# A change to a kernel

A Trainium2 kernel in raw Bass. Each change is traced through the code before it is run; then its result is given, and at the end why.

## The inputs

From the reference program:

~~~python
kernel_name = 'mk_macaron_d1_jaxref_r8_ae3ad2'
~~~

The reference program's inputs, by name, type and shape:

~~~text
L0_attn_x: float32 [4, 1024, 256]
L0_attn_Wq_sem: float32 [128, 256]
L0_attn_Wk_sem: float32 [128, 256]
L0_attn_Wq_geo: float32 [128, 256]
L0_attn_Wk_geo: float32 [128, 256]
L0_attn_Wv: float32 [256, 256]
L0_attn_Wo: float32 [256, 256]
L0_ffn_proj1: float32 [1024, 256]
L0_ffn_proj1_bias: float32 [1024]
L0_ffn_proj2: float32 [256, 1024]
L0_ffn_proj2_bias: float32 [256]
L0_ffn_gate_w: float32 [256, 8]
~~~

## The kernel

This version passes the check below. Parts that the changes do not touch are left out, as marked.

~~~python
from contextlib import ExitStack
import numpy as np
import concourse.bass as bass
from concourse import mybir
F32 = mybir.dt.float32
F32R = mybir.dt.float32r
BF16 = mybir.dt.bfloat16
ALU = mybir.AluOpType
ACT = mybir.ActivationFunctionType
AX = mybir.AxisListType
P = 128
B, S, D, HID, H = 4, 1024, 256, 1024, 16
DQ, DV = 16, 16
CH = 512
NCH = B * S // CH
CPB = S // CH
TT = CH // P
KT = D // P
MT = HID // P
GH = 4
HG = H // GH
NG = B * HG
QT = S // P
NPART = 3
Q_BLOCKS = (0, 0, 1, 1, 0, 2)
K_BLOCKS = (0, 1, 0, 1, 2, 0)
NB = len(Q_BLOCKS)
ROWS = NB * DQ
ROWS_M = ROWS + NPART
VW = 32
EPS = 1e-5
SCALE = 0.25
NEG = -3.0e38
RING = 3
PASSES = ((0, 0), (1, 0), (0, 1))
UNITS = [(c, j) for c in range(2) for j in range(4 * (c + 1))]
# ... lines 37 to 49 left out
ITEMS = score_items()
NI = len(ITEMS)
FIRST_HALF = sum(i < 4 for i, *_ in ITEMS)
STREAM = [("S", k) for k in range(NI)]
STREAM.insert(FIRST_HALF + 4, ("T0", 0))
STREAM.insert(3, ("T1", 0))
NS = len(STREAM)
BANKS = 3
assert NS % BANKS == RING % BANKS + 1
def spread_stream():
# ... lines 60 to 64 left out
    total, done, steps, x = sum(columns), 0, [], 0
# ... lines 66 to 73 left out
class Programs:
    def __init__(self, sync, gpsimd, scalar, vector, tensor, **signals):
        self.sync, self.gpsimd, self.scalar, self.vector, self.tensor = sync, gpsimd, scalar, vector, tensor
        self.signals = signals
# ... lines 78 to 80 left out
def hold(eng, sem, value, passed):
    if not isinstance(value, int) or value > 0:
        eng.wait_ge(sem, value)
        eng.sem_inc(passed, 1)
def macaron(nc, x, w1t, w2t, wqkt, wvt, wot, b1, b2, cos, sin, out):
    ctx = ExitStack()
    with ctx:
        sem = lambda name: ctx.enter_context(nc.semaphore(name))
        sb = lambda c, name, shape, dt=F32: c.enter_context(nc.sbuf_tensor(name, shape, dt))
        ps = lambda c, name, shape, dt=F32: c.enter_context(nc.psum_tensor(name, shape, dt))
        q_parts_d = nc.dram_tensor("q_parts_d", (B, NPART, H * DQ, S), BF16).ap()
        k_parts_d = nc.dram_tensor("k_parts_d", (B, NPART, H * DQ, S), BF16).ap()
        o_d = nc.dram_tensor("o_d", (NG * GH * VW, S), F32).ap()
        x1 = sb(ctx, "x1", [P, NCH * TT, D])
        v_all = sb(ctx, "v_all", [P, B, HG, CPB, TT, GH * DV])
        w1 = sb(ctx, "w1", [P, 2, KT, HID], F32R)
        w2 = sb(ctx, "w2", [P, 2, MT, D], F32R)
        wo = sb(ctx, "wo", [P, 2, KT, D], F32R)
        b1_sb = sb(ctx, "b1_sb", [P, MT])
# ... lines 100 to 170 stand in the diff
    ve_ready = [sem(f"ve_ready{n}") for n in range(2)]
    rstd_ready = [sem(f"rstd_ready{n}") for n in range(2)]
    xn_ready = [sem(f"xn_ready{n}") for n in range(2)]
    xt_ps_ready = [sem(f"xt_ps_ready{n}") for n in range(2)]
    xt_hi = [sem(f"xt_hi{n}") for n in range(2)]
    xt_lo = [sem(f"xt_lo{n}") for n in range(2)]
    base_ready, hid_done, gelu_done, h_hi, h_lo = (sem(n) for n in ("base_ready", "hid_done", "gelu_done", "h_hi", "h_lo"))
    y_done, x1_ready = sem("y_done"), sem("x1_ready")
    qkv_done, v_evac, rope_step = sem("qkv_done"), sem("v_evac"), sem("rope_step")
    part0, res_ready, part1, part2 = (sem(n) for n in ("part0", "res_ready", "part1", "part2"))
    stored = [sem(f"stored{n}") for n in range(4)]
    dve_passed, pool_passed = sem("a_dve_passed"), sem("a_pool_passed")
# ... lines 183 to 192 stand in the diff
            sp.dma_start(x_in[:], x_v[bass.ds(t, 1)].rearrange("o p a d -> (o p) a d")).then_inc(x_loaded, 16)
        def store(s):
            for i in range(4):
                dst = (q_parts_d, k_parts_d)[i // 2].rearrange("b n (c j) q -> b j c n q", j=4)
                sp.wait_ge(part2, 4 * s + i + 1)
                for jj in range(2):
                    d = dst[bass.ds(s // CPB, 1), 2 * (i % 2) + jj, :, :, bass.ds((s % CPB) * CH, CH)]
                    sp.dma_start(d.rearrange("o c n q -> (o c) n q"),
                                 parts[64 * jj:64 * jj + 64, i]).then_inc(stored[i], 16)
        for i in range(4):
            sp.sem_inc(stored[i], 32)
        load(0)
        for n, (src, _, _, _) in enumerate(weights):
            sp.dma_start(stage[n][:], src.rearrange("(k p) n -> p k n", p=P)).then_inc(w_loaded[n], 16)
            if n == 0:
                for dst, src in small:
                    sp.dma_start(dst, src).then_inc(small_loaded, 16)
        load(1)
# ... lines 211 to 222 stand in the diff
            pool.wait_ge(ve_ready[n], t + 1)
            nc.gpsimd.tensor_tensor(rstd[:, n], rstd[:, n], neg_half[:], ALU.pow).then_inc(rstd_ready[n], 1)
        def residual_base(t):
            hold(pool, x_loaded, 16 * (t + 1), pool_passed)
            for a in range(TT):
                nc.gpsimd.tensor_tensor(x1[:, bass.ds(TT * t + a, 1), :].rearrange("p o d -> p (o d)"),
                                        x_in[:, a], hb2[:], ALU.add).then_inc(base_ready, 1)
        nc.gpsimd.memset(ident[:], 0.0).then_inc(consts, 1)
        nc.gpsimd.memset(neg_half[:], -0.5).then_inc(consts, 1)
        pool.wait_ge(consts, 2)
        nc.gpsimd.affine_select(out=ident[:], in_=ident[:], compare_op=ALU.not_equal, fill=1.0,
                                base=0, pattern=[[-1, P]], channel_multiplier=1).then_inc(consts, 1)
# ... lines 235 to 240 stand in the diff
        with pool.Fori(1, NCH - 1) as t:
# ... lines 242 to 250 stand in the diff
            nc.scalar.activation(g[:, m % NGB], hid_ps[:, m % 2], ACT.Gelu, bias=b1_sb[:, m:m + 1]).then_inc(gelu_done, 1)
        def upper(t, m):
            act.wait_ge(gelu_done, MT * t + m + 1)
            nc.scalar.activation(h[:, 0, m], g[:, m % NGB], ACT.Copy).then_inc(h_hi, 1)
        def gelus(t, ms):
            for m in ms:
                hidden(t, m)
# ... lines 258 to 264 left out
        def qkv_parts(s):
            for i in range(4):
                act.wait_ge(stored[i], 32 * (s + 1))
                if i % 2 == 0:
                    act.wait_ge(qkv_done, 6 * s + i + 1)
                    src = qkv_ps[:, i % 2]
                else:
                    act.wait_ge(rope_step, 8 * s + 4 * (i // 2) + 4)
                    src = rot[:]
                nc.scalar.activation(parts[:, i, 0], src, ACT.Copy).then_inc(part0, 1)
                act.wait_ge(res_ready, 4 * s + i + 1)
                nc.scalar.activation(parts[:, i, 1], res[:, i % 2], ACT.Copy).then_inc(part1, 1)
            for n in range(2):
                act.wait_ge(qkv_done, 6 * s + 5 + n)
                dst = v_all[:, bass.ds(s // CPB, 1), :, bass.ds(s % CPB, 1), 2 * n:2 * n + 2, :]
                nc.scalar.activation(dst.rearrange("p o g e a c -> p (o g) (e a) c"),
                                     qkv_ps[:, n].rearrange("p (a g c) -> p g a c", a=2, g=HG),
                                     ACT.Copy).then_inc(v_evac, 1)
        def body(t, first=False, last=False):
            gelus(t, range(0, MT // 2))
            if not first:
                xt_upper(1, t - 1)
            gelus(t, range(MT // 2, MT))
            if not last:
                xt_upper(0, t + 1)
            if not first:
                qkv_parts(t - 1)
# ... lines 292 to 294 left out
        act.sem_inc(v_evac, 2)
        act.wait_ge(small_loaded, 16 * len(small))
        nc.scalar.activation(hb2[:], hb2[:], ACT.Copy, scale=0.5).then_inc(hb2_ready, 1)
        weight_upper(0)
        xt_upper(0, 0)
        for n in range(1, len(weights)):
            weight_upper(n)
        act.wait_ge(w_lo, 2)
        body(0, first=True)
        with act.Fori(1, NCH - 1) as t:
            body(t)
# ... lines 306 to 313 stand in the diff
            hold(dve, xn_ready[n], TT * t, dve_passed)
            if n:
                hold(dve, x1_ready, TT * (t + 1), dve_passed)
            else:
                hold(dve, x_loaded, 16 * (t + 1), dve_passed)
            for a in range(TT):
                nc.vector.bn_stats(stats[:, n, a], src_of(n, t, a)).then_inc(stats_done[n], 1)
            for a in range(TT):
                hold(dve, stats_done[n], TT * t + a + 1, dve_passed)
# ... lines 323 to 332 left out
        def h_lower(t, ms):
            for m in ms:
                dve.wait_ge(h_hi, MT * t + m + 1)
                nc.vector.tensor_tensor(h[:, 1, m], g[:, m % NGB], h[:, 0, m].bitcast(F32),
                                        ALU.subtract).then_inc(h_lo, 1)
        def xt_lower(n, t):
            for k in range(KT):
                dve.wait_ge(xt_hi[n], KT * t + k + 1)
                nc.vector.tensor_tensor(xt[n][:, 1, k], tr_ps[:, k], xt[n][:, 0, k].bitcast(F32),
                                        ALU.subtract).then_inc(xt_lo[n], 1)
        def part_two(s, i):
# ... lines 344 to 351 stand in the diff
                    step = 8 * s + 4 * (i // 2)
                    if i == 3:
                        dve.wait_ge(part2, 4 * s + 2)
                    nc.vector.tensor_tensor(rot[:], qkv_ps[:, 1], cos_sb[:, at], ALU.mult).then_inc(rope_step, 1)
                    nc.vector.tensor_tensor(res[0:64, 1], qkv_ps[64:128, 1], sin_sb[64:128, at], ALU.mult).then_inc(rope_step, 1)
                    nc.vector.tensor_tensor(res[64:128, 1], qkv_ps[0:64, 1], sin_sb[0:64, at], ALU.mult).then_inc(rope_step, 1)
                    dve.wait_ge(rope_step, step + 3)
                    nc.vector.tensor_tensor(rot[:], rot[:], res[:, 1], ALU.add).then_inc(rope_step, 1)
                dve.wait_ge(part0, 4 * s + i + 1)
                src = rot[:] if i % 2 else qkv_ps[:, 0]
# ... lines 362 to 375 left out
        def body(t, first=False, last=False):
            h_lower(t, range(0, MT // 2))
            if not last:
                ln_stats(0, t + 1)
            if not first:
                xt_lower(1, t - 1)
            if not last:
                ln_apply(0, t + 1)
            h_lower(t, range(MT // 2, MT))
            if not last:
                xt_lower(0, t + 1)
            if not first:
# ... lines 388 to 393 stand in the diff
            nc.vector.tensor_tensor(weights[n][1][:, 1], stage[n][:], weights[n][1][:, 0].bitcast(F32),
                                    ALU.subtract).then_inc(w_lo, 1)
        ln_stats(0, 0)
        ln_apply(0, 0)
        weight_lower(0)
        xt_lower(0, 0)
        for n in range(1, len(weights)):
            weight_lower(n)
        dve.wait_ge(w_lo, len(weights))
        dve.wait_ge(small_loaded, 16 * len(small))
        body(0, first=True)
# ... lines 405 to 414 stand in the diff
                wait(pe, xt_lo[1], KT * (t - 1))
            else:
                wait(pe, xt_lo[0], KT * (t + 2) if not isinstance(t, int) else KT * min(t + 2, NCH))
            for k in range(KT):
                for a in range(TT):
                    last = nc.tensor.transpose(tr_ps[:, k, P * a:P * (a + 1)], xn[:, a, P * k:P * (k + 1)], ident[:])
                last.then_inc(xt_ps_ready[n], 1)
        def ffn_up(t, ms):
            pe.wait_ge(xt_lo[0], KT * (t + 1))
            for m in ms:
                wait(pe, gelu_done, MT * t + m - 1)
                for k in range(KT):
                    last = mm3(nc, hid_ps[:, m % 2], lambda p: w1[:, p, k, P * m:P * (m + 1)],
                               lambda p: xt[0][:, p, k], None, k, KT)
                last.then_inc(hid_done, 1)
        def ffn_down(t, a):
# ... lines 431 to 434 left out
            for k in range(MT):
                if a == 0:
                    pe.wait_ge(h_lo, MT * t + k + 1)
                last = mm3(nc, y_ps[:, a // 2, (a % 2) * D:(a % 2 + 1) * D],
                           lambda p: h[:, p, k, P * a:P * (a + 1)], lambda p: w2[:, p, k], None, k, MT)
            last.then_inc(y_done, 1)
        def qk(s, m):
            if m == 0:
                pe.wait_ge(xt_lo[1], KT * (s + 1))
            if m < 2:
                pe.wait_ge(v_evac, 2 * s + m + 1)
            else:
                pe.wait_ge(res_ready, 4 * s + m - 1)
            for k in range(KT):
                last = mm3(nc, qkv_ps[:, m % 2], lambda p: wqk[:, p, k, P * m:P * (m + 1)],
                           lambda p: xt[1][:, p, k], None, k, KT)
            last.then_inc(qkv_done, 1)
        def values(s, n):
            pe.wait_ge(res_ready, 4 * s + 3 + n)
            for a in range(2):
                for k in range(KT):
                    tile = 2 * n + a
                    last = mm3(nc, qkv_ps[:, n, a * D:(a + 1) * D],
                               lambda p: xt[1][:, p, k, P * tile:P * (tile + 1)],
                               lambda p: wv[:, p, k], None, k, KT)
            last.then_inc(qkv_done, 1)
        def body(t, first=False, last=False):
# ... lines 462 to 467 left out
            for a in range(TT):
                if not first:
# ... lines 470 to 472 left out
                    elif a < 3:
                        qk(t - 1, a + 1)
                    else:
                        values(t - 1, 0)
                ffn_down(t, a)
            if not first:
                values(t - 1, 1)
        pe.wait_ge(consts, 3)
        transposes(0, 0)
        pe.wait_ge(w_lo, 1)
        body(0, first=True)
# ... lines 484 to 495 stand in the diff
        q_st.append(sb(ctx, f"q_st{n}", [P, 2, GH, CH], BF16))
        k_st.append(sb(ctx, f"k_st{n}", [P, GH, S], BF16))
# ... lines 498 to 511 stand in the diff
    pv_ps = ps(ctx, "pv_ps", [P, CH])
    loaded = [sem(f"stack_loaded{n}") for n in range(RING)]
    consts, ones_rows, va_ready = sem("b_consts"), sem("ones_rows"), sem("va_ready")
    s_done, max_done, nmax1_ready = sem("s_done"), sem("max_done"), sem("nmax1_ready")
    nt_done, n_row_ready, split_step = sem("nt_done"), sem("n_row_ready"), sem("split_step")
    m_rows = [sem(f"m_rows{n}") for n in range(2)]
# ... lines 518 to 524 stand in the diff
    o_v = o_d.rearrange("(g p) q -> g p q", p=P)
    v_v = v_all[:].rearrange("p b g c a w -> p (b g) (c a) w")
    def groups(eng, body):
        body(0, 0)
        with eng.Fori(0, (NG - 1) // RING - 1) as i:
            for r in range(1, RING + 1):
                body(RING * i + r, r % RING)
        for g in range(NG - RING, NG):
# ... lines 533 to 539 stand in the diff
                src = ks_v[bass.ds(g // HG, 1), K_BLOCKS[n], bass.ds(g % HG, 1)]
                sp.dma_start(k_st[r][rows], src.rearrange("o e r h q -> (o e r) h q")).then_inc(loaded[r], 16)
                for half in range(2):
                    src = qs_v[bass.ds(g // HG, 1), Q_BLOCKS[n], bass.ds(g % HG, 1), :, :, CH * half:CH * (half + 1)]
                    sp.dma_start(q_st[r][rows, half], src.rearrange("o e r h q -> (o e r) h q")).then_inc(loaded[r], 16)
        def max_rows(half, g, r):
            sp.wait_ge(n_row_ready, 2 * g + half + 1)
            sp.dma_start(q_st[r][ROWS:ROWS_M, half].rearrange("p h (t q) -> p (h t) q", q=P),
                         n_row[half][:]).then_inc(m_rows[half], 16)
        def store(c, g):
# ... lines 550 to 556 stand in the diff
                load(g + 2, (r + 2) % RING)
            if isinstance(g, int) and g in steps:
                sp.wait_ge(st_done, 2 * NU * g + 1)
                steps[g]()
            if not isinstance(g, int) or g + 1 < NG:
# ... lines 562 to 586 stand in the diff
                                  ).then_inc(va_ready, 1)
        def split(half, g):
            k = 2 * g + half
            wait(pool, nt_done, k - 1)
            if half == 0:
                hold(pool, max_done, NI * g + FIRST_HALF, pool_passed)
            else:
                hold(pool, nmax1_ready, g + 1, pool_passed)
            nc.gpsimd.tensor_copy(n_part[half][:, 0], nmax[half][:]).then_inc(split_step, 1)
            pool.wait_ge(split_step, 4 * k + 1)
            nc.gpsimd.tensor_tensor(n_res[half][:], nmax[half][:], n_part[half][:, 0], ALU.subtract).then_inc(split_step, 1)
            hold(pool, split_step, 4 * k + 2, pool_passed)
            nc.gpsimd.tensor_copy(n_part[half][:, 1], n_res[half][:]).then_inc(split_step, 1)
            pool.wait_ge(split_step, 4 * k + 3)
            nc.gpsimd.tensor_tensor(n_part[half][:, 2], n_res[half][:], n_part[half][:, 1], ALU.subtract).then_inc(split_step, 1)
        def body(g, r):
            split(1, g)
# ... lines 604 to 615 stand in the diff
            bank = (r + STREAM.index(("S", k))) % BANKS
            src = s_ps[:, bank, 0:w * len(heads)].rearrange("p (h k) -> p h k", k=w)
            h0, h1 = heads[0], heads[-1] + 1
            if i < 4:
# ... lines 620 to 635 stand in the diff
            act.wait_ge(nt_done, 2 * g + half + 1)
            wait(act, m_rows[half], 16 * g)
            nc.scalar.activation(n_row[half][:], s_ps[0:NPART * GH * 4, bank, 0:P], ACT.Copy).then_inc(n_row_ready, 1)
        def exps(g, u, r):
            _, w = unit_span(*UNITS[u])
            for hp in range(2):
                act.wait_ge(st_done, 2 * (NU * g + u) + hp + 1)
                if hp == 0:
                    wait(act, pv_done, NU * g + u - RING + 1)
                nc.scalar.activation(probs[u % RING][:, 2 * hp:2 * hp + 2, 0:w], st_ps[hp][:, :, 0:w], ACT.Exp,
# ... lines 646 to 655 left out
        def body(g, r):
            for u in range(NU):
                exps(g, u, r)
                if is_last(g) and u in steps:
                    steps[u]()
                if u == 4:
                    evacuate(0, g)
                if u == 0 and not (isinstance(g, int) and g == 0):
                    evacuate(1, g - 1)
            if is_last(g):
# ... lines 666 to 672 stand in the diff
            y = x - BANKS
            g, y = (g, y) if y >= 0 else (g - 1, y + NS)
            kind, k = STREAM[y]
            if isinstance(g, int) and (g < 0 or (g == 0 and kind == "T1")):
                return
            if kind == "S":
                pe.wait_ge(max_done, NI * g + k + 1)
            elif kind == "T0":
                pe.wait_ge(n_row_ready, 2 * g + 1)
            else:
                pe.wait_ge(n_row_ready, 2 * (g - 1) + 2)
        def stream(g, x, r):
# ... lines 685 to 687 left out
            if kind == "S":
                _, _, heads, k0, w = ITEMS[k]
                i = ITEMS[k][0]
                for n, hd in enumerate(heads):
                    o = s_ps[:, bank, n * w:(n + 1) * w]
                    diagonal = k0 + w == P * (i + 1)
                    last = nc.tensor.matmul(o, q_st[r][0:ROWS, i // 4, hd, P * (i % 4):P * (i % 4 + 1)],
                                            k_st[r][0:ROWS, hd, k0:k0 + w], start=True, stop=not diagonal)
                    if diagonal:
                        last = nc.tensor.matmul(o[:, w - P:w], ident_bf[:], mask_bf[:], start=False, stop=True)
# ... lines 698 to 703 left out
        def scores(g, u, hp, r):
# ... lines 705 to 709 left out
            for n in range(2):
                hd = 2 * hp + n
                last = nc.tensor.matmul(st_ps[hp][:, n, 0:w], k_st[r][0:ROWS_M, hd, P * j:P * (j + 1)],
                                        q_st[r][0:ROWS_M, c, hd, q0 - CH * c:q0 - CH * c + w],
                                        start=True, stop=u not in DIAG)
                if u in DIAG:
                    last = nc.tensor.matmul(st_ps[hp][:, n, 0:P], ident_bf[:], mask_t_bf[:], start=False, stop=True)
            last.then_inc(st_done, 1)
        def sums(g, u, r):
            c, j = UNITS[u]
            q0, w = unit_span(c, j)
            pe.wait_ge(exp_done, 2 * (NU * g + u) + 2)
            if j == 0:
                wait(pe, o_ready, 2 * g + c)
                if c == 0:
                    pe.wait_ge(va_ready, g + 1)
            for hd in range(GH):
                last = nc.tensor.matmul(pv_ps[VW * hd:VW * (hd + 1), q0 - CH * c:q0 - CH * c + w],
# ... lines 728 to 734 stand in the diff
                    if x == 0 and not is_last(g):
                        pe.wait_ge(loaded[nxt], PER_LOAD * ((g + 1) // RING + 1))
                    if not is_last(g) or STREAM[x][0] == "T1":
                        stream(g + 1, x, nxt)
            for u in range(NU):
                scores(g, u, 0, r)
# ... lines 741 to 743 left out
                if u:
                    sums(g, u - 1, r)
                elif not (isinstance(g, int) and g == 0):
                    sums(g - 1, NU - 1, (r - 1) % RING)
                stream_step(u, 2)
                if is_last(g) and u in steps:
# ... lines 750 to 764 stand in the diff
    sem = lambda name: sems.enter_context(nc.semaphore(name))
    h = sb(ctx, "c_h", [P, 2, MT, CH], F32R)
    NGB = 4
    g = sb(ctx, "c_g", [P, NGB, CH])
    y = sb(ctx, "c_y", [P, TT, D])
    num = sb(ctx, "num", [P, KT, CH])
# ... lines 771 to 773 left out
    xn = sb(ctx, "c_xn", [P, TT, D])
    att_p = sb(ctx, "att_p", [P, 2, KT, CH], F32R)
    xt = sb(ctx, "c_xt", [P, 2, KT, CH], F32R)
# ... lines 777 to 783 left out
    tr_ps = ps(ctx, "c_tr_ps", [P, KT, CH])
    o_loaded, rden_ready, att_ready, att_hi, att_lo, wo_done, x2_ready = (
        sem(n) for n in ("o_loaded", "rden_ready", "att_ready", "att_hi", "att_lo", "wo_done", "x2_ready"))
    stats_done, mean_ready, ve_ready, rstd_ready, xn_ready = (
        sem(n) for n in ("c_stats_done", "c_mean_ready", "c_ve_ready", "c_rstd_ready", "c_xn_ready"))
    xt_ps_ready, xt_hi, xt_lo, base_ready = (sem(n) for n in ("c_xt_ps_ready", "c_xt_hi", "c_xt_lo", "c_base_ready"))
    hid_done, gelu_done, h_hi, h_lo = (sem(n) for n in ("c_hid_done", "c_gelu_done", "c_h_hi", "c_h_lo"))
    y_done, y_ready, y_stored = sem("c_y_done"), sem("c_y_ready"), sem("c_y_stored")
    dve_passed, pool_passed = sem("c_dve_passed"), sem("c_pool_passed")
    o_v = o_d.rearrange("(b k e s r) q -> b k s e r q", b=B, k=KT, s=2, r=DV)
    out_v = out.rearrange("(n a p) d -> n p a d", a=TT, p=P)
    def sync(sp):
        def load(t):
            wait(sp, att_ready, t)
            for k in range(KT):
                for s, dst in ((0, num), (1, den)):
                    src = o_v[bass.ds(t // CPB, 1), k, s, :, :, bass.ds((t % CPB) * CH, CH)]
                    sp.dma_start(dst[:, k, :], src.rearrange("o e r q -> (o e) r q")).then_inc(o_loaded, 16)
        def store(t):
            sp.wait_ge(y_ready, TT * (t + 1))
            sp.dma_start(out_v[bass.ds(t, 1)].rearrange("o p a d -> (o p) a d"), y[:]).then_inc(y_stored, 16)
        def early(t):
            sp.wait_ge(b.signals["o_stored"][t], 16 * HG)
            load(t)
        def main():
            load(2)
            store(0)
            with sp.Fori(1, NCH - 2) as t:
                load(t + 2)
                store(t)
            store(NCH - 2)
            store(NCH - 1)
            sp.wait_ge(y_stored, 16 * NCH)
        return {NG - 2: lambda: early(0), NG - 1: lambda: early(1)}, main
    def gpsimd(pool):
        def norm(t):
            hold(pool, mean_ready, TT * (t + 1), pool_passed)
            nc.gpsimd.tensor_scalar(ve[:], mv[:, :, 1], EPS, None, ALU.add).then_inc(ve_ready, 1)
            pool.wait_ge(ve_ready, t + 1)
            nc.gpsimd.tensor_tensor(rstd[:], ve[:], neg_half[:], ALU.pow).then_inc(rstd_ready, 1)
        def residual_base(t):
            hold(pool, xn_ready, TT * (t + 1), pool_passed)
            for a in range(TT):
                place = x1[:, bass.ds(TT * t + a, 1), :].rearrange("p o d -> p (o d)")
                nc.gpsimd.tensor_tensor(place, place, hb2[:], ALU.add).then_inc(base_ready, 1)
        norm(0)
        residual_base(0)
        norm(1)
        residual_base(1)
        with pool.Fori(1, NCH - 1) as t:
            norm(t + 1)
            residual_base(t + 1)
# ... lines 836 to 857 left out
        def body(t, nxt=True, second=True):
            gelus(t, range(MT // 2))
            gelus(t, range(MT // 2, MT))
            if nxt:
                xt_upper(t + 1)
            if second:
                att_upper(t + 2)
        def main():
            att_upper(1)
            xt_upper(0)
            body(0)
            with act.Fori(1, NCH - 2) as t:
                body(t)
            body(NCH - 2, second=False)
            body(NCH - 1, nxt=False, second=False)
# ... lines 873 to 922 left out
        def body(t, nxt=True, second=True):
            h_lower(t, range(1))
            if nxt:
                residual_attention(t + 1)
                statistics(t + 1)
            h_lower(t, range(1, MT // 2))
            if nxt:
                normalize(t + 1)
            h_lower(t, range(MT // 2, MT))
            if nxt:
                xt_lower(t + 1)
            if second:
                attention_rows(t + 2)
                att_lower(t + 2)
            residual(t)
# ... lines 938 to 984 left out
        def body(t, nxt=True, projected=False):
            ffn_up(t, range(2))
            if nxt and not projected:
                project(t + 1)
            ffn_up(t, range(2, MT))
            if nxt:
                transposes(t + 1)
            ffn_down(t)
        def main():
            pe.wait_ge(b.signals["o_ready"], 2 * NG)
            transposes(0)
            project(1)
            body(0, projected=True)
            with pe.Fori(1, NCH - 1) as t:
                body(t)
            body(NCH - 1, nxt=False)
# ... lines 1001 to 1008 left out
def kernel(**inputs):
# ... lines 1010 to 1014 left out
    wqk = np.concatenate([rows(a[n]) for n in ("attn_Wq_sem", "attn_Wq_geo", "attn_Wk_sem", "attn_Wk_geo")])
    cos, sin = rope_tables()
# ... lines 1017 to 1024 left out
    args = [nc.dram_tensor(k, v.shape, mybir.dt.from_np(v.dtype), kind="ExternalInput").ap() for k, v in arrays.items()]
    args.append(nc.dram_tensor("out_0", (B * S, D), F32, kind="ExternalOutput").ap())
# ... lines 1027 to 1029 left out
~~~

## The check

Each version is built for the chip and then run in the instruction-level simulator with its race detector on. The run must end, and the outputs must be finite and agree with the reference within bounds. A version can fail by a data race, a semaphore race, a deadlock, NaN or inf, wrong values, a read of memory that it has not written, or a refusal by the build. The simulator fills memory that was never written with NaN and refuses most reads of bytes that still belong to an earlier tile.

## Change 1, to the kernel above

~~~diff
--- before.py
+++ after.py
@@ -100,71 +100,87 @@
         hb2 = sb(ctx, "hb2", [P, D])
         ident = sb(ctx, "ident", [P, P])
         neg_half = sb(ctx, "neg_half", [P, TT])
+        b_small = phase_b_small(nc, ctx, sb)
         with ExitStack() as actx:
-            wqk = sb(actx, "wqk", [P, 2, KT, 4 * P], F32R)
-            wv = sb(actx, "wv", [P, 2, KT, D], F32R)
-            cos_sb = sb(actx, "cos_sb", [P, S])
-            sin_sb = sb(actx, "sin_sb", [P, S])
-            weights = [(w1t, w1, KT, HID), (w2t, w2, MT, D), (wqkt, wqk, KT, 4 * P), (wvt, wv, KT, D),
-                       (wot, wo, KT, D)]
-            small = [(b1_sb[:], b1), (hb2[:], b2.partition_broadcast(P)), (cos_sb[:], cos), (sin_sb[:], sin)]
-            phase_a(nc, actx, sb, ps, weights, small, x, x1, v_all, w1, w2, wqk, wv, b1_sb, hb2, ident, neg_half, cos_sb,
-                    sin_sb, q_parts_d, k_parts_d)
-        with ExitStack() as sems:
-            with ExitStack() as bctx:
-                b = phase_b(nc, sems, bctx, sb, ps, v_all, q_parts_d, k_parts_d, o_d)
-            with ExitStack() as cctx:
-                c = phase_c(nc, sems, cctx, sb, ps, b, x1, w1, w2, wo, b1_sb, hb2, ident, neg_half, o_d, out)
-                block = cctx.enter_context(nc.Block())
-                @block.sync
-                def _(sp):
-                    steps, main = c.sync(sp)
-                    b.sync(sp, steps)
-                    main()
-                @block.gpsimd
-                def _(pool):
-                    b.gpsimd(pool)
-                    c.gpsimd(pool)
-                @block.scalar
-                def _(act):
-                    steps, main = c.scalar(act)
-                    b.scalar(act, steps)
-                    main()
-                @block.vector
-                def _(dve):
-                    b.vector(dve)
-                    c.vector(dve)
-                @block.tensor
-                def _(pe):
-                    steps, main = c.tensor(pe)
-                    b.tensor(pe, steps)
-                    main()
+            a = phase_a(nc, ctx, actx, sb, ps, x, x1, v_all, (w1t, w2t, wqkt, wvt, wot), (w1, w2, wo), (b1, b2, cos, sin),
+                        b1_sb, hb2, ident, neg_half, q_parts_d, k_parts_d)
+        with ExitStack() as bctx:
+            b = phase_b(nc, ctx, bctx, sb, ps, b_small, v_all, q_parts_d, k_parts_d, o_d)
+        with ExitStack() as cctx:
+            c = phase_c(nc, ctx, cctx, sb, ps, b, x1, w1, w2, wo, b1_sb, hb2, ident, neg_half, o_d, out)
+            block = cctx.enter_context(nc.Block())
+            @block.sync
+            def _(sp):
+                load_first, attention = b.sync(sp)
+                early, rest = c.sync(sp)
+                a.sync(sp, load_first)
+                a.signals["all_done"](sp)
+                attention(early)
+                rest()
+            @block.gpsimd
+            def _(pool):
+                constants, first_buffers, first_split, attention = b.gpsimd(pool)
+                a.gpsimd(pool, constants, first_buffers)
+                first_split()
+                a.signals["all_done"](pool)
+                attention()
+                c.gpsimd(pool)
+            @block.scalar
+            def _(act):
+                early, rest = c.scalar(act)
+                a.scalar(act)
+                b.scalar(act, early)
+                rest()
+            @block.vector
+            def _(dve):
+                first_maxima, attention = b.vector(dve)
+                a.vector(dve, first_maxima)
+                attention()
+                c.vector(dve)
+            @block.tensor
+            def _(pe):
+                first_scores, attention = b.tensor(pe)
+                early, rest = c.tensor(pe)
+                a.tensor(pe, first_scores)
+                a.signals["all_done"](pe)
+                attention(early)
+                rest()
 def mm3(nc, out, w, acts, w_last, k, nk):
     for n, (pw, pa) in enumerate(PASSES):
         last = nc.tensor.matmul(out, w(pw), acts(pa), start=(k == 0 and n == 0),
                                 stop=(k == nk - 1 and n == len(PASSES) - 1))
     return last
-def phase_a(nc, ctx, sb, ps, weights, small, x, x1, v_all, w1, w2, wqk, wv, b1_sb, hb2, ident, neg_half, cos_sb, sin_sb,
+def phase_a(nc, sems, ctx, sb, ps, x, x1, v_all, weights_d, weights_kept, small_d, b1_sb, hb2, ident, neg_half,
             q_parts_d, k_parts_d):
-    sem = lambda name: ctx.enter_context(nc.semaphore(name))
+    sem = lambda name: sems.enter_context(nc.semaphore(name))
     x_in = sb(ctx, "x_in", [P, TT, D])
+    xt = [sb(ctx, "xt0", [P, 2, KT, CH], F32R)]
+    NGB = 4
+    g = sb(ctx, "g", [P, NGB, CH])
+    shapes = [(KT, HID), (MT, D), (KT, 4 * P), (KT, D), (KT, D)]
+    with ExitStack() as c:
+        stage = [sb(c, f"stage{n}", [P, kt, w]) for n, (kt, w) in enumerate(shapes)]
+    h = sb(ctx, "h", [P, 2, MT, CH], F32R)
+    wqk = sb(ctx, "wqk", [P, 2, KT, 4 * P], F32R)
+    wv = sb(ctx, "wv", [P, 2, KT, D], F32R)
+    parts = sb(ctx, "parts", [P, 4, NPART, CH], BF16)
+    res = sb(ctx, "res", [P, 2, CH])
+    rot = sb(ctx, "rot", [P, CH])
+    cos_sb = sb(ctx, "cos_sb", [P, S])
+    sin_sb = sb(ctx, "sin_sb", [P, S])
+    xn = sb(ctx, "xn", [P, TT, D])
+    xt.append(sb(ctx, "xt1", [P, 2, KT, CH], F32R))
     stats = sb(ctx, "stats", [P, 2, TT, 6])
     mv = sb(ctx, "mv", [P, 2, TT, 2])
     rstd = sb(ctx, "rstd", [P, 2, TT])
-    xn = sb(ctx, "xn", [P, TT, D])
-    xt = [sb(ctx, f"xt{n}", [P, 2, KT, CH], F32R) for n in range(2)]
-    NGB = 4
-    g = sb(ctx, "g", [P, NGB, CH])
-    with ExitStack() as c:
-        stage = [sb(c, f"stage{n}", [P, kt, w]) for n, (_, _, kt, w) in enumerate(weights)]
-    h = sb(ctx, "h", [P, 2, MT, CH], F32R)
-    rot = sb(ctx, "rot", [P, CH])
-    res = sb(ctx, "res", [P, 2, CH])
-    parts = sb(ctx, "parts", [P, 4, NPART, CH], BF16)
+    w1, w2, wo = weights_kept
+    weights = [(src, dst, kt, w) for src, dst, (kt, w) in zip(weights_d, (w1, w2, wqk, wv, wo), shapes)]
+    b1, b2, cos, sin = small_d
+    small = [(b1_sb[:], b1), (hb2[:], b2.partition_broadcast(P)), (cos_sb[:], cos), (sin_sb[:], sin)]
+    qkv_ps = ps(ctx, "qkv_ps", [P, 2, CH])
+    tr_ps = ps(ctx, "tr_ps", [P, KT, CH])
     hid_ps = ps(ctx, "hid_ps", [P, 2, CH])
     y_ps = ps(ctx, "y_ps", [P, 2, CH])
-    tr_ps = ps(ctx, "tr_ps", [P, KT, CH])
-    qkv_ps = ps(ctx, "qkv_ps", [P, 2, CH])
     x_loaded = sem("x_loaded")
     stats_done = [sem(f"stats_done{n}") for n in range(2)]
     mean_ready = [sem(f"mean_ready{n}") for n in range(2)]
@@ -183,10 +199,21 @@
     w_loaded = [sem(f"w_loaded{n}") for n in range(len(weights))]
     w_hi, w_lo, small_loaded, consts, hb2_ready = (
         sem(n) for n in ("w_hi", "w_lo", "small_loaded", "consts", "hb2_ready"))
-    block = ctx.enter_context(nc.Block())
+    def first_free(eng):
+        eng.wait_ge(xn_ready[0], TT * NCH)
+        eng.wait_ge(base_ready, TT * NCH)
+        eng.wait_ge(hid_done, MT * NCH)
+        eng.wait_ge(h_lo, MT * NCH)
+    def all_done(eng):
+        eng.wait_ge(y_done, TT * NCH)
+        eng.wait_ge(x1_ready, TT * NCH)
+        eng.wait_ge(qkv_done, 6 * NCH)
+        eng.wait_ge(v_evac, 2 * NCH + 2)
+        eng.wait_ge(part2, 4 * NCH)
+        for i in range(4):
+            eng.wait_ge(stored[i], 32 * (NCH + 1))
     x_v = x.rearrange("(n a p) d -> n p a d", a=TT, p=P)
-    @block.sync
-    def _(sp):
+    def sync(sp, load_first):
         def load(t):
             wait(sp, xn_ready[0], TT * t)
             wait(sp, base_ready, TT * t)
@@ -211,12 +238,13 @@
         with sp.Fori(1, NCH - 1) as t:
             load(t + 1)
             store(t - 1)
+        first_free(sp)
+        for i in range(4):
+            sp.wait_ge(stored[i], 32 * (CPB + 1))
+        load_first()
         store(NCH - 2)
         store(NCH - 1)
-        for i in range(4):
-            sp.wait_ge(stored[i], 32 * (NCH + 1))
-    @block.gpsimd
-    def _(pool):
+    def gpsimd(pool, constants, first_buffers):
         def rstd_of(n, t):
             hold(pool, mean_ready[n], TT * (t + 1), pool_passed)
             nc.gpsimd.tensor_scalar(rstd[:, n], mv[:, n, :, 1], EPS, None, ALU.add).then_inc(ve_ready[n], 1)
@@ -235,6 +263,7 @@
         rstd_of(0, 0)
         pool.wait_ge(hb2_ready, 1)
         residual_base(0)
+        constants()
         rstd_of(0, 1)
         residual_base(1)
         rstd_of(1, 0)
@@ -242,9 +271,12 @@
             rstd_of(0, t + 1)
             residual_base(t + 1)
             rstd_of(1, t)
+        first_free(pool)
+        pool.wait_ge(v_evac, 2 * CPB + 2)
+        pool.sem_inc(pool_passed, 1)
+        first_buffers()
         rstd_of(1, NCH - 1)
-    @block.scalar
-    def _(act):
+    def scalar(act):
         def hidden(t, m):
             act.wait_ge(hid_done, MT * t + m + 1)
             wait(act, h_lo, MT * t + m + 1 - NGB)
@@ -306,8 +338,7 @@
         body(NCH - 1, last=True)
         xt_upper(1, NCH - 1)
         qkv_parts(NCH - 1)
-    @block.vector
-    def _(dve):
+    def vector(dve, first_maxima):
         def src_of(n, t, a):
             return x_in[:, a] if n == 0 else x1[:, bass.ds(TT * t + a, 1), :].rearrange("p o d -> p (o d)")
         def ln_stats(n, t):
@@ -344,8 +375,10 @@
             dve.wait_ge(part1, 4 * s + i + 1)
             nc.vector.tensor_tensor(parts[:, i, 2], res[:, i % 2], parts[:, i, 1],
                                     ALU.subtract).then_inc(part2, 1)
-        def qkv_parts(s):
+        def qkv_parts(s, beside=None):
             for i in range(4):
+                if beside:
+                    beside(i)
                 if i % 2:
                     dve.wait_ge(qkv_done, 6 * s + i + 1)
                     at = bass.ds((s % CPB) * CH, CH)
@@ -388,6 +421,9 @@
                 qkv_parts(t - 1)
             residual(t)
             ln_stats(1, t)
+            if last:
+                first_maxima(0)
+                first_maxima(1)
             ln_apply(1, t)
         def weight_lower(n):
             dve.wait_ge(w_hi, n + 1)
@@ -405,10 +441,14 @@
         with dve.Fori(1, NCH - 1) as t:
             body(t)
         body(NCH - 1, last=True)
+        first_maxima(2)
         xt_lower(1, NCH - 1)
-        qkv_parts(NCH - 1)
-    @block.tensor
-    def _(pe):
+        def beside(i):
+            if i:
+                first_maxima(2 * i + 1)
+                first_maxima(2 * i + 2)
+        qkv_parts(NCH - 1, beside)
+    def tensor(pe, first_scores):
         def transposes(n, t):
             pe.wait_ge(xn_ready[n], TT * (t + 1))
             if n == 0:
@@ -484,12 +524,37 @@
         with pe.Fori(1, NCH - 1) as t:
             body(t)
         body(NCH - 1, last=True)
+        pe.wait_ge(gelu_done, MT * NCH)
+        pe.wait_ge(x1_ready, TT * NCH)
+        for k in range(3):
+            first_scores(k)
         transposes(1, NCH - 1)
-        for m in range(4):
-            qk(NCH - 1, m)
+        first_scores(3)
+        first_scores(4)
+        qk(NCH - 1, 0)
+        qk(NCH - 1, 1)
+        first_scores(5)
+        first_scores(6)
+        qk(NCH - 1, 2)
+        first_scores(7)
+        first_scores(8)
+        qk(NCH - 1, 3)
+        first_scores(9)
         for n in range(2):
             values(NCH - 1, n)
-def phase_b(nc, sems, ctx, sb, ps, v_all, q_parts_d, k_parts_d, o_d):
+    return Programs(sync, gpsimd, scalar, vector, tensor, all_done=all_done)
+FIRST = 9
+def phase_b_small(nc, ctx, sb):
+    ident_bf = sb(ctx, "ident_bf", [P, P], BF16)
+    mask_bf = sb(ctx, "mask_bf", [P, P], BF16)
+    mask_t_bf = sb(ctx, "mask_t_bf", [P, P], BF16)
+    nmax = [sb(ctx, f"nmax{n}", [P, GH, 4]) for n in range(2)]
+    pmax = sb(ctx, "pmax", [P, GH, 4, 2])
+    n_res = [sb(ctx, f"n_res{n}", [P, GH, 4]) for n in range(2)]
+    n_part = [sb(ctx, f"n_part{n}", [P, NPART, GH, 4], BF16) for n in range(2)]
+    n_row = [sb(ctx, f"n_row{n}", [NPART * GH * 4, P], BF16) for n in range(2)]
+    return ident_bf, mask_bf, mask_t_bf, nmax, pmax, n_res, n_part, n_row
+def phase_b(nc, sems, ctx, sb, ps, small, v_all, q_parts_d, k_parts_d, o_d):
     sem = lambda name: sems.enter_context(nc.semaphore(name))
     q_st, k_st, va, probs = [], [], [], []
     for n in range(RING):
@@ -498,14 +563,7 @@
         va.append(sb(ctx, f"va{n}", [P, QT, GH, VW]))
         if n == 0:
             probs = [sb(ctx, f"probs{m}", [P, GH, CH]) for m in range(RING)]
-    ident_bf = sb(ctx, "ident_bf", [P, P], BF16)
-    mask_bf = sb(ctx, "mask_bf", [P, P], BF16)
-    mask_t_bf = sb(ctx, "mask_t_bf", [P, P], BF16)
-    nmax = [sb(ctx, f"nmax{n}", [P, GH, 4]) for n in range(2)]
-    pmax = sb(ctx, "pmax", [P, GH, 4, 2])
-    n_res = [sb(ctx, f"n_res{n}", [P, GH, 4]) for n in range(2)]
-    n_part = [sb(ctx, f"n_part{n}", [P, NPART, GH, 4], BF16) for n in range(2)]
-    n_row = [sb(ctx, f"n_row{n}", [NPART * GH * 4, P], BF16) for n in range(2)]
+    ident_bf, mask_bf, mask_t_bf, nmax, pmax, n_res, n_part, n_row = small
     o_sb = [sb(ctx, f"o_sb{n}", [P, CH]) for n in range(2)]
     st_ps = [ps(ctx, f"st_ps{n}", [P, 2, CH]) for n in range(2)]
     s_ps = ps(ctx, "s_ps", [P, BANKS, CH])
@@ -518,7 +576,7 @@
     st_done, exp_done, pv_done = (sem(n) for n in ("st_done", "exp_done", "pv_done"))
     o_ready, pool_passed = sem("o_ready"), sem("b_pool_passed")
     o_stored = [sem(f"o_stored{n}") for n in range(2)]
-    NCONST = 6 + RING
+    NCONST = 6
     PER_LOAD = 16 * 3 * NB
     qs_v = q_parts_d.rearrange("b n (e h r) q -> b n e r h q", h=GH, r=DQ)
     ks_v = k_parts_d.rearrange("b n (e h r) q -> b n e r h q", h=GH, r=DQ)
@@ -533,7 +591,7 @@
             body(g, g % RING)
     def is_last(g):
         return isinstance(g, int) and g == NG - 1
-    def sync(sp, steps):
+    def sync(sp):
         def load(g, r):
             for n in range(NB):
                 rows = slice(DQ * n, DQ * (n + 1))
@@ -550,7 +608,7 @@
             sp.wait_ge(o_ready, 2 * g + c + 1)
             sp.dma_start(o_v[bass.ds(g, 1), :, CH * c:CH * (c + 1)].rearrange("o p q -> (o p) q"),
                          o_sb[c][:]).then_inc(o_stored[c], 16)
-        def body(g, r):
+        def body(g, r, steps):
             max_rows(1, g, r)
             if not isinstance(g, int) or g + 2 < NG:
                 sp.wait_ge(st_done, 2 * NU * g + 1)
@@ -562,25 +620,30 @@
                 max_rows(0, g + 1, (r + 1) % RING)
             store(0, g)
             store(1, g)
-        load(0, 0)
-        load(1, 1)
-        max_rows(0, 0, 0)
-        groups(sp, body)
-        for c in range(2):
-            sp.wait_ge(o_stored[c], 16 * NG)
+        def main(steps):
+            load(1, 1)
+            max_rows(0, 0, 0)
+            groups(sp, lambda g, r: body(g, r, steps))
+            for c in range(2):
+                sp.wait_ge(o_stored[c], 16 * NG)
+        return lambda: load(0, 0), main
     def gpsimd(pool):
-        nc.gpsimd.memset(ident_bf[:], 0.0).then_inc(consts, 1)
-        nc.gpsimd.memset(mask_bf[:], 0.0).then_inc(consts, 1)
-        nc.gpsimd.memset(mask_t_bf[:], 0.0).then_inc(consts, 1)
-        for r in range(RING):
-            nc.gpsimd.memset(va[r][:, :, :, DV:VW], 1.0).then_inc(consts, 1)
-        pool.wait_ge(consts, 3)
-        nc.gpsimd.affine_select(out=mask_t_bf[:], in_=mask_t_bf[:], compare_op=ALU.is_ge, fill=NEG, base=0,
-                                pattern=[[1, P]], channel_multiplier=-1).then_inc(consts, 1)
-        nc.gpsimd.affine_select(out=ident_bf[:], in_=ident_bf[:], compare_op=ALU.not_equal, fill=1.0, base=0,
-                                pattern=[[-1, P]], channel_multiplier=1).then_inc(consts, 1)
-        nc.gpsimd.affine_select(out=mask_bf[:], in_=mask_bf[:], compare_op=ALU.is_ge, fill=NEG, base=0,
-                                pattern=[[-1, P]], channel_multiplier=1).then_inc(consts, 1)
+        def constants():
+            nc.gpsimd.memset(ident_bf[:], 0.0).then_inc(consts, 1)
+            nc.gpsimd.memset(mask_bf[:], 0.0).then_inc(consts, 1)
+            nc.gpsimd.memset(mask_t_bf[:], 0.0).then_inc(consts, 1)
+            pool.wait_ge(consts, 3)
+            nc.gpsimd.affine_select(out=mask_t_bf[:], in_=mask_t_bf[:], compare_op=ALU.is_ge, fill=NEG, base=0,
+                                    pattern=[[1, P]], channel_multiplier=-1).then_inc(consts, 1)
+            nc.gpsimd.affine_select(out=ident_bf[:], in_=ident_bf[:], compare_op=ALU.not_equal, fill=1.0, base=0,
+                                    pattern=[[-1, P]], channel_multiplier=1).then_inc(consts, 1)
+            nc.gpsimd.affine_select(out=mask_bf[:], in_=mask_bf[:], compare_op=ALU.is_ge, fill=NEG, base=0,
+                                    pattern=[[-1, P]], channel_multiplier=1).then_inc(consts, 1)
+        def ones(r):
+            nc.gpsimd.memset(k_st[r][ROWS:ROWS_M], 1.0).then_inc(ones_rows, 1)
+            pool.wait_ge(ones_rows, 2 * r + 1)
+            nc.gpsimd.memset(va[r][:, :, :, DV:VW], 1.0).then_inc(ones_rows, 1)
+            hold(pool, ones_rows, 2 * r + 2, pool_passed)
         def values(g, r):
             nc.gpsimd.tensor_copy(va[r][:, :, :, 0:DV],
                                   v_v[:, bass.ds(g, 1), :, :].rearrange("p o j (h d) -> p (o j) h d", h=GH)
@@ -604,12 +667,15 @@
             if not is_last(g):
                 values(g + 1, (r + 1) % RING)
                 split(0, g + 1)
-        values(0, 0)
-        split(0, 0)
-        groups(pool, body)
+        def first_buffers():
+            ones(0)
+            values(0, 0)
+        def main():
+            ones(1)
+            ones(2)
+            groups(pool, body)
+        return constants, first_buffers, lambda: split(0, 0), main
     def vector(dve):
-        for r in range(RING):
-            nc.vector.memset(k_st[r][ROWS:ROWS_M], 1.0).then_inc(ones_rows, 1)
         def maxima(g, k, r):
             i, part, heads, _, w = ITEMS[k]
             dve.wait_ge(s_done, NI * g + k + 1)
@@ -620,16 +686,18 @@
                 nc.vector.tensor_reduce(nmax[0][:, h0:h1, i], src, axis=AX.X, op=ALU.max, negate=True).then_inc(max_done, 1)
             else:
                 nc.vector.tensor_reduce(pmax[:, h0:h1, i - 4, part], src, axis=AX.X, op=ALU.max).then_inc(max_done, 1)
-        def all_maxima(g, r):
-            for k in range(NI):
+        def all_maxima(g, r, first=0):
+            for k in range(first, NI):
                 maxima(g, k, r)
             dve.wait_ge(max_done, NI * (g + 1))
             nc.vector.tensor_reduce(nmax[1][:], pmax[:], axis=AX.X, op=ALU.max, negate=True).then_inc(nmax1_ready, 1)
         def body(g, r):
             if not is_last(g):
                 all_maxima(g + 1, (r + 1) % RING)
-        all_maxima(0, 0)
-        groups(dve, body)
+        def main():
+            all_maxima(0, 0, FIRST)
+            groups(dve, body)
+        return lambda k: maxima(0, k, 0), main
     def scalar(act, steps):
         def row(half, g, r):
             bank = (r + STREAM.index((f"T{half}", 0))) % BANKS
@@ -666,7 +734,7 @@
                 evacuate(1, g)
         row(0, 0, 0)
         groups(act, body)
-    def tensor(pe, steps):
+    def tensor(pe):
         def slot_free(g, x):
             if isinstance(g, int) and g == NG:
                 return
@@ -728,7 +796,7 @@
                                         va[r][:, j, hd, :], probs[u % RING][:, hd, 0:w],
                                         start=j == 0, stop=j == 4 * (c + 1) - 1)
             last.then_inc(pv_done, 1)
-        def body(g, r):
+        def body(g, r, steps):
             nxt = (r + 1) % RING
             def stream_step(u, n):
                 for x in STEPS[3 * u + n]:
@@ -750,15 +818,18 @@
                     steps[u]()
             if is_last(g):
                 sums(g, NU - 1, r)
-        pe.wait_ge(consts, NCONST)
-        pe.wait_ge(ones_rows, RING)
-        pe.wait_ge(loaded[0], PER_LOAD)
-        for x in range(NS):
-            if STREAM[x][0] != "T1":
+        def first_scores(k):
+            if k == 0:
+                pe.wait_ge(consts, NCONST)
+                pe.wait_ge(loaded[0], PER_LOAD)
+            stream(0, STREAM.index(("S", k)), 0)
+        def main(steps):
+            for x in range(STREAM.index(("S", FIRST)) + 1, NS):
                 stream(0, x, 0)
-        groups(pe, body)
-    return Programs(sync, gpsimd, scalar, vector, tensor,
-                           o_stored=o_stored, o_ready=o_ready, n_row_ready=n_row_ready)
+            pe.wait_ge(ones_rows, 2 * RING)
+            groups(pe, lambda g, r: body(g, r, steps))
+        return first_scores, main
+    return Programs(sync, gpsimd, scalar, vector, tensor, o_stored=o_stored, o_ready=o_ready, n_row_ready=n_row_ready)
 T_AT = {n: next((k // 3, min(k % 3, 1)) for k in range(3 * NU) if STREAM.index((f"T{n}", 0)) in STEPS[k])
         for n in range(2)}
 def phase_c(nc, sems, ctx, sb, ps, b, x1, w1, w2, wo, b1_sb, hb2, ident, neg_half, o_d, out):
~~~

### Trace

1. The diff, hunk by hunk.
- `macaron`: three phases share one `nc.Block()`; all semaphores live in the outer `ctx`; `phase_b_small` allocates masks, `nmax`, `pmax`, `n_res`, `n_part`, `n_row` outside the phase stacks.
- `phase_a` allocations: SBUF order becomes `x_in`, `xt0`, `g`, then `h`, `wqk` and the rest; PSUM order becomes `qkv_ps`, `tr_ps`, `hid_ps`, `y_ps`.
- New `first_free` and `all_done` wait groups.
- SP: `load_first` (`load(0, 0)`) moves before `store(NCH - 2)`.
- Pool: `constants()` early, `first_buffers()` before `rstd_of(1, NCH - 1)`.
- DVE: `first_maxima(0..8)` interleaved in the tail of phase A.
- PE: `first_scores(0..9)` interleaved in the tail of phase A.
- Phase B: `NCONST = 6`; the `k_st` ones rows move from DVE to Pool in `ones(r)`; `ones_rows` target becomes `2 * RING`; the mains start after `FIRST = 9`.

2. Semaphore count. Phase A names 1 + 14 + 5 + 2 + 3 + 4 + 4 + 2 + 5 + 5 = 45, B about 22, C about 25. The Trainium skill page "Trainium Kernel Development and Optimization" gives 256 per core; some of them are reserved, but 92 fit.

3. SBUF aliasing, per partition, if each closed stack is reused from the same base. Phase A: `x_in` 4096 B, `xt0` 8192 B, `g` 8192 B, so 0 to 20480. `h` covers 20480 to 53248 and `wqk` starts there. Phase B: `q_st0` 8192, `k_st0` 8192, `va0` 8·4·32·4 = 4096, so 0 to 20480. The early writes `load(0, 0)`, `ones(0)` and `values(0, 0)` land exactly on `x_in`, `xt0` and `g`. `probs` (24576 B) covers 20480 to 45056, inside `h`. Ring 1 starts at 45056, in `h`, and runs on over `wqk` and `wv`.

4. Does `first_free` cover every user of those bytes? `x_in` readers: `ln_apply(0, ·)` (`xn_ready[0]` 32, after the stats) and `residual_base` (`base_ready` 32). `xt0` readers: `xt_lower(0, ·)`, whose `xt_lo[0]` `ffn_up` waits for, and `ffn_up` (`hid_done` 64). `g` readers: `upper`, then `h_lower`, which waits `h_hi` and raises `h_lo` to 64. SP and Pool both call `first_free` before writing, which closes it.

5. DRAM source of `load(0, 0)`: batch 0, chunks 0 and 1. `stored[i]` starts at 32 and gains 32 per store, so `32 * (CPB + 1)` = 96 means stores 0 and 1. Could store 2's early increments fill 96 while store 1 is in flight? Store s+1 waits `part2` of chunk s+1, which follows ACT's `wait_ge(stored[i], 32 * (s + 1))` for that chunk, so one store per semaphore is in flight at a time. `values(0, 0)` reads `v_all` batch 0 after `v_evac` 2·2 + 2 = 6, the preload plus two chunks. Both reads are ordered.

6. `ones(0)` writes `k_st[0][ROWS:ROWS_M]`, partitions 96 to 98, on SBUF, legal for Pool. The loads write rows 0 to 95, disjoint partitions. `ones_rows` counts 1, 2 for r = 0, then 3, 4 and 5, 6; PE waits for 6 before `scores` reads `ROWS_M` rows. The early `stream` reads only `0:ROWS`. `ones(1)` and `ones(2)` follow `all_done(pool)`. `consts`: three memsets and three selects give 6, equal to `NCONST`.

7. PSUM aliasing. Phase A: `qkv_ps` banks 0–1, `tr_ps` 2–3, `hid_ps` 4–5, `y_ps` 6–7. Phase B: `st_ps` 0–3, `s_ps` 4–6, `pv_ps` 7. Early scores write banks 4–6. PE first waits `gelu_done` 64 (readers of `hid_ps`) and `x1_ready` 32 (`residual`, taken as the reader of `y_ps`; its lines are left out). `st_ps` and `pv_ps` are written only after `all_done(pe)`.

8. Which slots do the ten calls use? `STREAM` has T1 at index 3, so S0–S2 sit at x = 0–2 and Sk at x = k+1 for k ≥ 3, up to T0. Assuming `stream` calls `slot_free` (lines 685–687 are left out), x waits on entry x − 3:
- S0, S1, S2: g = −1, return.
- S3 (x=4): S1, `max_done` 2. S4 (x=5): S2, `max_done` 3.
- S5 (x=6): T1 with g == 0, return. Bank 0 was last used by S0, covered by the earlier wait for 2.
- S6 (x=7): S3, 4. S7: S4, 5. S8: S5, 6. S9 (x=10): S6, 7.

9. Can PE and DVE wait on each other? DVE order: stats(1,7), max 0, max 1, apply, max 2, `xt_lower`, i=0, max 3, max 4, i=1, max 5, max 6, i=2, max 7, max 8, i=3.
- Max 0 and 1 need S0 and S1, which need `x1_ready` 32 (issued earlier on DVE) and `loaded[0]`. SP's `first_free` and `store(5)` need only DVE work ahead of `residual(7)`.
- `ln_apply(1,7)` needs Pool's `rstd_of(1,7)`, behind `first_buffers`, whose waits are already met.
- PE's transposes follow apply. S3 needs max 1 and S4 needs max 2, both issued before `xt_lower`.
- `qk` 0 needs `xt_lo[1]`; then S5 is free, S6 needs max 3, after i=0, which needs `qk` 0 only.
- `qk` 2 needs `res_ready` 4s+1 (i=0). S7 needs max 4. S8 needs max 5, after i=1, which needs `qk` 1 and S5.
- `qk` 3 needs i=1; S9 needs max 6. Max 7 and 8 need S7 and S8, issued before `qk` 3.
- i=2 needs `stored[2]`, from `store(6)`, which follows `load_first` without a compute wait in between.
No cycle forms.

10. Is any entry skipped or doubled? PE's main starts after S9; DVE's starts at `maxima` 9, matching. T0 is inserted at `FIRST_HALF + 4`, final index `FIRST_HALF + 5`. It is skipped only if that is below S9's index, meaning `FIRST_HALF` ≤ 5. With widths 128, 256, 384, 512 and four heads in 512 columns, i = 0..3 needs 1 + 2 + 4 + 4 = 11 items, at least 10 by column count. `score_items` is left out, but the bank size forces T0 after S9.

11. `first_split()` runs on Pool before `all_done`. It holds for `max_done` ≥ `FIRST_HALF`, 11. Max 9 and 10 need S9 and S10; S10 comes after `all_done(pe)`, whose counts need nothing from Pool beyond `rstd_of(1,7)`. `nmax`, `n_part` and `n_res` have their own bytes. The wait resolves.

12. ACT and DVE call no `all_done`. ACT's `row` waits `nt_done`, raised by PE after `all_done(pe)`, and writes `n_row`, unaliased. `exps` writes `probs` over `h` after `st_done`, also behind `all_done(pe)` with `y_done` 32. `o_sb` is written later still. DVE writes only `nmax` and `pmax`. SP's `load(1, 1)` and `max_rows` follow `all_done(sp)`. `all_done` targets: `qkv_done` 48, `v_evac` 18, `part2` 32, `stored` 288, each the final count.

13. Bank sharing between engines: early maxima read banks 4–6 after `s_done`, while ACT reads banks 0–3 only once `gelu_done` is 64. No bank is touched by two engines unordered.

14. Space: the phase A total is unchanged apart from about 2 KiB of small tensors moved outward; phase C carries that extra. Its allocations are partly left out, so no total is formed.

15. Weighing. No fault is certain or shown possible. The riskiest new accesses are `load(0, 0)` over `x_in`, `xt0` and `g`, closed by `first_free(sp)`, and the early scores into banks 4–6, closed by `pe.wait_ge(gelu_done, MT * NCH)` and `pe.wait_ge(x1_ready, TT * NCH)`. Remaining doubt lies in allocator padding and phase C's early writes over phase A bytes. The forecast is a pass.

Verdict before the run: it passes the check (chance of passing: 66 in 100).

### Result

The version failed with a data race.

~~~text
RaceCondition: Serialization hazard (Pool instruction with Q7 core 6 writing SBUF partitions 96-111 then Pool instruction with Q7 core 0 writing SBUF partitions 96-111): the earlier instruction is Pool instruction #85 and engine Pool is only synchronized with Pool instructions through #84 when the current instruction issues; two Q7 cores both reading, or both writing, the same 16 SBUF partitions at the same time can corrupt data and hang the Pool engine (seen on trn2 hardware). Make the Pool engine wait for the earlier instruction's completion before it issues the current one.
Earlier instruction:
I-749 :  PL TensorTensor wait:S[split_step]>=3 out=[dt.bfloat16@n_part0_set+32:[[48, 128], [1, 16]]] in=[dt.float32@n_res0_set:[[16, 128], [1, 16]], dt.bfloat16@n_part0_set+16:[[48, 128], [1, 16]]] op=AluOpType.subtract  update:S[split_step]++1
Current instruction:
I-759 :  PL Memset wait:S[stored3]>=288 out=[dt.bfloat16@k_st1_set+393216:[[4096, 3], [1, 4096]]] mode=Const constant=16256  update:S[ones_rows]++1
~~~

## Trying a fix

The earlier instruction, I-749 (Pool #85), is the last subtract of `split(0, 0)`: it writes `n_part[0][:, 2]` over 128 partitions, so Q7 core 6 has partitions 96-111. It raises `split_step` to 4, but Pool has waited only for 3, which covers #84. The current one, I-759, is the `k_st[1][ROWS:ROWS_M]` memset in `ones(1)`. It starts at partition 96, and cores count from the operand's start, so core 0 takes those partitions. Its `stored3` wait for 288 ends `all_done`, none of whose counts proves #85 complete. The change set this off by moving the ones rows from DVE to Pool, directly after `first_split()`. Pool must wait for `split_step` 4 before `ones(1)`; later `split` calls keep their order. `ones(2)` already follows a hold on `ones(1)`'s second memset.

~~~diff
--- before.py
+++ after.py
@@ -672,4 +672,5 @@
             values(0, 0)
         def main():
+            hold(pool, split_step, 4, pool_passed)
             ones(1)
             ones(2)
~~~

The hold counts the fourth increment of `split(0, 0)`, so core 6 has finished before core 0 starts on partitions 96-98. All four increments are issued earlier on Pool, so no new deadlock arises, and the fifth comes from `split(1, 0)`, ordered after this wait. `ones(0)` ran before the reported pair without an error. The remaining risk is a second fault in attention or phase C, which the first failure hid; a pass is still likelier. Chance of passing: 79 in 100.

The patched version passed the check.

The run bears out the cause: with the hold on `split_step` 4 in front of `ones(1)` the check passes. The patched version was not run on a chip. The patch cures the fault by a real wait for the last subtract of `split(0, 0)`. It gives up only the overlap of that subtract with the `ones(1)` memset and adds an increment of `pool_passed`; no part of the change is taken back.

## Why change 1 failed

The rule comes from the message: two Q7 cores must not both read, or both write, the same 16 SBUF partitions at once. Here both write, and the bytes differ. The Trainium skill page "GPSIMD Engine Reference" agrees that consecutive Pool instructions are no barrier between cores.

In the passing kernel DVE wrote these rows, so the subtract had no such Pool neighbour. The message reports corruption and hangs on trn2; no chip run is shown.

The trace in hindsight. Step 6 stopped short: "`ones(1)` and `ones(2)` follow `all_done(pool)`" is true, but it was taken as closure. That wait orders the memset against phase A's users of the aliased bytes, not against the Pool instruction before it. Step 11 visited `first_split()` for deadlock and byte overlap only, and no step looked at the Pool neighbours of the moved memset. Step 15's "No fault is certain or shown possible" was false for that reason.

A hint stood in `ones` itself, where `pool.wait_ge(ones_rows, 2 * r + 1)` separates the 3-partition memset from a write to unrelated `va` bytes.

Step 2 miscounted: eight semaphore pairs give 16, so phase A has 47, B 21, C 25, total 93, still under the 256 on the core, of which some are reserved. Step 9's "which needs `qk` 0 only" left out ACT's `act.wait_ge(stored[i], 32 * (s + 1))` at i = 0, which `store(6)` meets; that makes no cycle. Its "without a compute wait in between" passes over the `part2` waits inside `store(6)`, which `qkv_parts(6)` meets ahead of `residual(7)` on DVE.

To carry over. When an instruction moves onto Pool and its operand starts at another partition than those of the Pool instructions around it, check whether different Q7 cores would both read, or both write, the same 16 SBUF partitions. Where they would, Pool must know, by a direct wait, through other waits or by an explicit drain, that the earlier instruction has completed before it issues the later one, even where the bytes differ. A group of waits on other engines' counts supplies that order only if one of those counts follows from that completion.
